# A change to a kernel

A Trainium2 kernel in Tile for eight cores. Each change is traced through the code before it is run; then its result is given, and at the end why.

## The inputs

From the reference program:

~~~python
kernel_name = 'mk_recurrent_d1_jaxref_r4_5c5fb3'
~~~

The reference program's inputs, by name, type and shape, before any split over the cores:

~~~text
L0_attn_x: bfloat16 [32, 512, 256]
L0_attn_x_proj_w: bfloat16 [64, 256]
L0_attn_dt_proj_w: bfloat16 [256, 32]
L0_attn_dt_proj_b: bfloat16 [256]
L0_attn_A_log: bfloat16 [256, 16]
L0_attn_D: bfloat16 [256]
L0_attn_x_proj_b_w: bfloat16 [64, 256]
L0_attn_dt_proj_b_w: bfloat16 [256, 32]
L0_attn_dt_proj_b_b: bfloat16 [256]
L0_attn_A_b_log: bfloat16 [256, 16]
L0_attn_D_b: bfloat16 [256]
L0_ffn_Wp1: bfloat16 [256, 128]
L0_ffn_bp1: bfloat16 [128]
L0_ffn_Wp2: bfloat16 [128, 8]
L0_ffn_bp2: bfloat16 [8]
L0_ffn_W1: bfloat16 [8, 256, 512]
L0_ffn_b1: bfloat16 [8, 512]
L0_ffn_W2: bfloat16 [8, 512, 256]
L0_ffn_b2: bfloat16 [8, 256]
L0_ffn_Wo: bfloat16 [256, 256]
L0_ffn_bo: bfloat16 [256]
~~~

## The kernel

This version passes the check below. Lines that stand in the diff are not repeated here, as marked.

~~~python
import concourse.bass as bass
import concourse.tile as tile
from concourse import mybir
from concourse.kernels.custom_comms.mesh import tile_mesh_allgather_device
F32 = mybir.dt.float32
BF = mybir.dt.bfloat16
ACTF = mybir.ActivationFunctionType
ALU = mybir.AluOpType
ET = mybir.EngineType
# ... lines 10 to 17 stand in the diff
    V, S, G, T, SY = nc.vector, nc.scalar, nc.gpsimd, nc.tensor, nc.sync
    from contextlib import ExitStack
    with ExitStack() as st:
# ... lines 21 to 194 stand in the diff
            lg = cst.tile([1, 4, 8], F32, name="lg")
# ... lines 196 to 205 stand in the diff
                b2 = cst.tile([128, 2], BF, name="b2_%d" % b)
                SY.dma_start(out=w1[:], in_=ins[Q + "W1"][bass.ds(e, 1), :, :].rearrange("e (h p) f -> p (e h) f", p=128))
                SY.dma_start(out=w2[:], in_=ins[Q + "W2"][bass.ds(e, 1), :, :].rearrange("e (h p) f -> p (e h) f", p=128))
                SY.dma_start(out=b1[:], in_=ins[Q + "b1"][bass.ds(e, 1), :].rearrange("e (h p) -> p (e h)", p=128))
# ... lines 210 to 354 stand in the diff
~~~

## The check

Each version is built for the chip and then run in the instruction-level simulator with its race detector on. The run must end, and the outputs must be finite and agree with the reference within bounds. A version can fail by a data race, a semaphore race, a deadlock, NaN or inf, wrong values, a read of memory that it has not written, or a refusal by the build. The simulator fills memory that was never written with NaN and refuses most reads of bytes that still belong to an earlier tile. Tile gives a tile its slot at its first write; tiles of one tag take their slots in the order in which the code first writes them, while other ready work may be reordered; a deadlock over slots is found when the kernel is built.

## Change 1, to the kernel above

~~~diff
--- before.py
+++ after.py
@@ -10,8 +10,16 @@
 NB, L, DI, NS, R = 4, 512, 256, 16, 32
 P = "L0_attn_"
 Q = "L0_ffn_"
+LA = 10
+SK = 6
 def input_shard_spec():
     return {"L0_attn_x": (("core_a", "core_b", "hbm"), None, None)}
+def is_b(g, k, s):
+    if g == 0 and k == 0 and s < 3:
+        return False
+    if g == 1 and k == 1 and s >= NS - 4:
+        return False
+    return s % 2 == 1
 def kernel(tc, ins, outs):
     nc = tc.nc
     x_in, out = ins[P + "x"], outs[0]
@@ -21,174 +29,221 @@
         cst = st.enter_context(tc.sbuf_pool(name="cst", bufs=1))
         big = st.enter_context(tc.sbuf_pool(name="big", bufs=2))
         wk = st.enter_context(tc.sbuf_pool(name="wk", bufs=2))
-        ap_ = st.enter_context(tc.sbuf_pool(name="ap", bufs=6))
-        hp = st.enter_context(tc.sbuf_pool(name="hp", bufs=4))
-        dgp = st.enter_context(tc.sbuf_pool(name="dgp", bufs=4))
+        ap_ = st.enter_context(tc.sbuf_pool(name="ap", bufs=LA))
+        hp = st.enter_context(tc.sbuf_pool(name="hp", bufs=6))
+        dgp = st.enter_context(tc.sbuf_pool(name="dgp", bufs=3))
+        drp = st.enter_context(tc.tile_pool(name="drp", bufs=1, space=bass.MemoryType.DRAM))
         bxp = st.enter_context(tc.psum_pool(name="bxp", bufs=2))
         yp = st.enter_context(tc.psum_pool(name="yp", bufs=1))
         mp = st.enter_context(tc.psum_pool(name="mp", bufs=2))
-        st.enter_context(tc.manual_schedule(engines={ET.PE, ET.Activation}))
+        st.enter_context(tc.manual_schedule(engines={ET.PE, ET.Activation, ET.DVE, ET.Pool}))
         def ps(shape, dt=F32):
             return mp.tile(shape, dt, name="m", tag="m")
-        xs = []
-        for g in range(2):
-            xg = big.tile([128, 8, DI], BF, name="xg")
-            for b in range(2):
-                SY.dma_start(out=xg[:, b * 4:b * 4 + 4, :], in_=x_in[g * 2 + b, :, :].rearrange("(j p) d -> p j d", p=128))
-            xs.append(xg)
-        pw = cst.tile([128, DI], BF, name="pw")
-        pbc = cst.tile([64, DI], BF, name="pbc")
-        for k, nm in enumerate(("x_proj_w", "x_proj_b_w")):
-            w = ins[P + nm]
-            S.dma_start(out=pw[k * 64:k * 64 + 32, :], in_=w[0:32, :])
-            S.dma_start(out=pw[k * 64 + 32:k * 64 + 64, :], in_=w[0:32, :])
-            S.dma_start(out=pbc[k * 32:k * 32 + 32, :], in_=w[32:64, :])
-        dtw = cst.tile([128, 2, 2, 2, R], BF, name="dtw")
+        xs = [cst.tile([128, 4, DI], BF, name="x%d" % b) for b in range(NB)]
+        def ldx(b):
+            SY.dma_start(out=xs[b][:], in_=x_in[b, :, :].rearrange("(j p) d -> p j d", p=128))
+        xl = cst.tile([4, DI], BF, name="xl")
+        pw = cst.tile([64, 2, DI], BF, name="pw")
+        dtw = cst.tile([128, 2, 2, R], BF, name="dtw")
         al = cst.tile([128, 2, 2, NS], BF, name="al")
         dsm = cst.tile([128, 2, 2, 2], BF, name="dsm")
-        for k, (a, b_, c, d_) in enumerate((("dt_proj_w", "A_log", "D", "dt_proj_b"), ("dt_proj_b_w", "A_b_log", "D_b", "dt_proj_b_b"))):
-            for dup in range(2):
-                S.dma_start(out=dtw[:, :, k, dup, :], in_=ins[P + a][:, :].rearrange("(h p) r -> p h r", p=128))
-            S.dma_start(out=al[:, :, k, :], in_=ins[P + b_][:, :].rearrange("(h p) r -> p h r", p=128))
-            S.dma_start(out=dsm[:, 0, k, :], in_=ins[P + c][:].rearrange("(h p) -> p h", p=128))
-            S.dma_start(out=dsm[:, 1, k, :], in_=ins[P + d_][:].rearrange("(h p) -> p h", p=128))
+        wp1 = cst.tile([128, 2, 128], BF, name="wp1")
+        wp2 = cst.tile([128, 8], BF, name="wp2")
+        bp1 = cst.tile([128, 1], BF, name="bp1")
+        bp2 = cst.tile([1, 8], BF, name="bp2")
+        wo = cst.tile([128, 2, DI], BF, name="wo")
+        bo = cst.tile([1, DI], BF, name="bo")
+        ldx(0)
+        S.dma_start(out=xl[:], in_=x_in[:, L - 1, :])
+        ldx(1)
+        S.dma_start(out=pw[:, 0, :], in_=ins[P + "x_proj_w"][:, :])
+        S.dma_start(out=pw[:, 1, :], in_=ins[P + "x_proj_b_w"][:, :])
+        SY.dma_start(out=wp1[:], in_=ins[Q + "Wp1"][:, :].rearrange("(h p) d -> p h d", p=128))
+        SY.dma_start(out=bp1[:], in_=ins[Q + "bp1"][:].unsqueeze(1))
+        names = (("dt_proj_w", "A_log", "D", "dt_proj_b"), ("dt_proj_b_w", "A_b_log", "D_b", "dt_proj_b_b"))
+        for k, (a, b_, c, d_) in enumerate(names):
+            SY.dma_start(out=dtw[:, :, k, :], in_=ins[P + a][:, :].rearrange("(h p) r -> p h r", p=128))
+            SY.dma_start(out=dsm[:, 1, k, :], in_=ins[P + d_][:].rearrange("(h p) -> p h", p=128))
+        SY.dma_start(out=wp2[:], in_=ins[Q + "Wp2"][:, :])
+        SY.dma_start(out=bp2[:], in_=ins[Q + "bp2"][:].unsqueeze(0))
+        for k, (a, b_, c, d_) in enumerate(names):
+            SY.dma_start(out=al[:, :, k, :], in_=ins[P + b_][:, :].rearrange("(h p) r -> p h r", p=128))
+            SY.dma_start(out=dsm[:, 0, k, :], in_=ins[P + c][:].rearrange("(h p) -> p h", p=128))
+        ldx(2)
+        ldx(3)
+        SY.dma_start(out=wo[:], in_=ins[Q + "Wo"][:, :].rearrange("(h p) d -> p h d", p=128))
+        SY.dma_start(out=bo[:], in_=ins[Q + "bo"][:].unsqueeze(0))
         ones = cst.tile([128, 128], BF, name="ones")
         ident = cst.tile([128, 128], BF, name="ident")
         identf = cst.tile([128, 128], F32, name="identf")
+        mhalf = cst.tile([128, 8], F32, name="mhalf")
+        mvx = cst.tile([128, 4, 5, 2], F32, name="mvx")
+        rsx = cst.tile([128, 4, 5], F32, name="rsx")
+        pre = cst.tile([128, 1], F32, name="pre")
         V.memset(ones[:], 1.0)
+        V.memset(mhalf[:], -0.5)
+        V.memset(mvx[:], 1.0)
+        S.activation(pre[:], mhalf[:, 0:1], ACTF.Gelu)
         G.affine_select(out=ident[:], in_=ones[:], pattern=[[1, 128]], compare_op=ALU.is_equal, fill=0.0, base=0, channel_multiplier=-1)
-        V.tensor_copy(identf[:], ident[:])
-        wo = cst.tile([128, 2, DI], BF, name="wo")
-        SY.dma_start(out=wo[:], in_=ins[Q + "Wo"][:, :].rearrange("(h p) d -> p h d", p=128))
-        bo = cst.tile([1, DI], BF, name="bo")
-        SY.dma_start(out=bo[:], in_=ins[Q + "bo"][:].unsqueeze(0))
-        wp1 = cst.tile([128, 2, 128], BF, name="wp1")
-        SY.dma_start(out=wp1[:], in_=ins[Q + "Wp1"][:, :].rearrange("(h p) d -> p h d", p=128))
-        wp2 = cst.tile([128, 8], BF, name="wp2")
-        SY.dma_start(out=wp2[:], in_=ins[Q + "Wp2"][:, :])
-        bp1 = cst.tile([128, 1], BF, name="bp1")
-        SY.dma_start(out=bp1[:], in_=ins[Q + "bp1"][:].unsqueeze(1))
-        bp2 = cst.tile([1, 8], BF, name="bp2")
-        SY.dma_start(out=bp2[:], in_=ins[Q + "bp2"][:].unsqueeze(0))
-        xl = cst.tile([4, DI], BF, name="xl")
-        SY.dma_start(out=xl[:], in_=x_in[:, L - 1, :])
-        eps = cst.tile([128, 1], F32, name="eps")
-        V.memset(eps[:], 1e-5)
+        G.tensor_copy(identf[:], ident[:])
+        def stat(xt, np_, mv):
+            bs = wk.tile([128, 6], F32, name="bs")
+            V.bn_stats(bs[:np_, :], xt)
+            V.bn_aggr(mv, bs[:np_, :])
+        def rstd(b, n):
+            v = wk.tile([128, 5], F32, name="ve")
+            V.tensor_scalar(v[:, 0:n], mvx[:, b, 0:n, 1], 1e-5, None, ALU.add)
+            G.tensor_tensor(rsx[:, b, 0:n], v[:, 0:n], mhalf[:, 0:n], ALU.pow)
+        xn = {}
+        def norm(b, j):
+            if j == 0:
+                xn[b] = wk.tile([128, 4, DI], BF, name="xn")
+            V.tensor_scalar(xn[b][:, j, :], xs[b][:, j, :], mvx[:, b, j, 0:1], rsx[:, b, j:j + 1], ALU.subtract, ALU.mult)
+        xnT = [cst.tile([128, 2, 1024], BF, name="xnT%d" % g) for g in range(2)]
+        def tpose(b, split):
+            g, o = b // 2, (b % 2) * 512
+            m = ps([128, 2, 4, 128], BF)
+            for h in range(2):
+                for j in range(4):
+                    T.transpose(m[:, h, j, :], xn[b][:, j, h * 128:h * 128 + 128], ident[:])
+            mm = m[:].rearrange("p h j t -> p h (j t)")
+            if split:
+                S.activation(xnT[g][:, 0, o:o + 512], mm[:, 0, :], ACTF.Copy)
+                V.tensor_copy(xnT[g][:, 1, o:o + 512], mm[:, 1, :])
+            else:
+                S.activation(xnT[g][:, :, o:o + 512], mm, ACTF.Copy)
+        pdT = cst.tile([128, 2, 64], BF, name="pdT")
+        pbT = cst.tile([128, 2, 64], BF, name="pbT")
+        dtwT = cst.tile([64, 2, 128], BF, name="dtwT")
+        Hh, Hl, BC = {}, {}, {}
+        BCs = [cst.tile([128, 8, 64], BF, name="BC%d" % g) for g in range(2)]
+        def hproj(b):
+            g, o = b // 2, (b % 2) * 512
+            m = ps([64, 512])
+            for h in range(2):
+                T.matmul(m[:], pdT[:, h, :], xnT[g][:, h, o:o + 512], start=(h == 0), stop=(h == 1))
+            Hh[b] = wk.tile([64, 512], BF, name="Hh")
+            Hl[b] = wk.tile([64, 512], BF, name="Hl")
+            S.activation(Hh[b][:], m[:], ACTF.Copy)
+            V.tensor_tensor(Hl[b][:], m[:], Hh[b][:], ALU.subtract)
+        def bcproj(b, eng):
+            g = b // 2
+            m = ps([128, 4, 64])
+            for j in range(4):
+                jj = (b % 2) * 4 + j
+                for h in range(2):
+                    T.matmul(m[:, j, :], xnT[g][:, h, jj * 128:jj * 128 + 128], pbT[:, h, :], start=(h == 0), stop=(h == 1))
+            o = BCs[g][:, (b % 2) * 4:(b % 2) * 4 + 4, :]
+            if eng is V:
+                V.tensor_copy(o, m[:])
+            else:
+                S.activation(o, m[:], ACTF.Copy)
+        de = [[cst.tile([128, 2, 1024], F32, name="de%d%d" % (g, k)) for k in range(2)] for g in range(2)]
+        dsf = cst.tile([128, 2, 2, 2], F32, name="dsf")
+        def softplus(b, k, h):
+            g, o = b // 2, (b % 2) * 512
+            m = ps([128, 512])
+            q = slice(k * 32, k * 32 + 32)
+            T.matmul(m[:], dtwT[q, h, :], Hh[b][q, :], start=True, stop=False, tile_position=(k * 32, 0))
+            T.matmul(m[:], dtwT[q, h, :], Hl[b][q, :], start=False, stop=True, tile_position=(k * 32, 0))
+            S.activation(de[g][k][:, h, o:o + 512], m[:], ACTF.Softplus, bias=dsf[:, 1, k, h:h + 1])
+        uT = {}
+        def uts(g, k):
+            if (g, k) not in uT:
+                uT[g, k] = big.tile([128, 8, DI], BF, name="uT", bufs=3)
+            return uT[g, k]
+        def umul(eng, g, k, h, lo, n):
+            u = wk.tile([128, 1024], BF, name="u")
+            eng.tensor_tensor(u[:, 0:n], de[g][k][:, h, lo:lo + n], xnT[g][:, h, lo:lo + n], ALU.mult)
+            return u
+        def utr(u, eng, g, k, h, lo, n):
+            c = n // 128
+            m = ps([128, 8, 128], BF)
+            for j in range(c):
+                T.transpose(m[:, j, :], u[:, j * 128:j * 128 + 128], ident[:])
+            o = uts(g, k)[:, lo // 128:lo // 128 + c, h * 128:h * 128 + 128]
+            if eng is V:
+                V.tensor_copy(o, m[:, 0:c, :])
+            else:
+                S.activation(o, m[:, 0:c, :], ACTF.Copy)
+        CTd = [drp.tile([32, 1024], BF, name="CTd%d" % g) for g in range(2)]
+        def ctrows(g):
+            ct = wk.tile([32, 1024], BF, name="ct", bufs=1)
+            for b in range(2):
+                m = ps([32, 512])
+                for h in range(2):
+                    T.matmul(m[:], pbT[:, h, 32:64], xnT[g][:, h, b * 512:b * 512 + 512], start=(h == 0), stop=(h == 1))
+                S.activation(ct[:, b * 512:b * 512 + 512], m[:], ACTF.Copy)
+                yield
+            SY.dma_start(out=CTd[g][:], in_=ct[:])
+        stat(xs[0][:, 0, :], 128, mvx[:, 0, 0, :])
+        stat(xs[0][:, 1, :], 128, mvx[:, 0, 1, :])
+        stat(xl[:], 4, mvx[:4, 0, 4, :])
+        stat(xs[0][:, 2, :], 128, mvx[:, 0, 2, :])
+        stat(xs[0][:, 3, :], 128, mvx[:, 0, 3, :])
+        rstd(0, 5)
+        for j in range(4):
+            stat(xs[1][:, j, :], 128, mvx[:, 1, j, :])
+        rstd(1, 4)
+        m = ps([128, 2, 2, 64], BF)
+        for h in range(2):
+            for k in range(2):
+                T.transpose(m[:, h, k, :], pw[:, k, h * 128:h * 128 + 128], ident[:64, :64])
+        S.activation(pdT[:].rearrange("p h (k r) -> p h k r", k=2), m[:, :, :, 0:32], ACTF.Copy)
+        for h in range(2):
+            S.activation(pbT[:, h, :].rearrange("p (q k s) -> p k q s", q=2, k=2), m[:, h, :, 32:64].rearrange("p k (q s) -> p k q s", q=2), ACTF.Copy)
+        m = ps([64, 2, 128], BF)
+        for h in range(2):
+            T.transpose(m[:, h, :], dtw[:, h].rearrange("p k r -> p (k r)"), ident[:])
+        S.activation(dtwT[:], m[:], ACTF.Copy)
+        G.tensor_copy(dsf[:, 1], dsm[:, 1])
+        wp1f = cst.tile([128, 2, 128], F32, name="wp1f")
+        G.tensor_copy(wp1f[:], wp1[:])
+        bp1f = cst.tile([128, 1], F32, name="bp1f")
+        G.tensor_copy(bp1f[:], bp1[:])
+        for j in range(4):
+            norm(0, j)
+        xln = cst.tile([4, DI], F32, name="xln")
+        V.tensor_scalar(xln[:], xl[:], mvx[:4, 0, 4, 0:1], rsx[:4, 0, 4:5], ALU.subtract, ALU.mult)
+        tpose(0, True)
+        m = ps([128, 2, 4])
+        for h in range(2):
+            T.transpose(m[:, h, :], xln[:, h * 128:h * 128 + 128], identf[:4, :4])
+        xlT = cst.tile([128, 2, 4], F32, name="xlT")
+        V.tensor_copy(xlT[:], m[:])
+        for j in range(4):
+            norm(1, j)
+        hproj(0)
+        m = ps([128, 4])
+        for h in range(2):
+            T.matmul(m[:], wp1f[:, h, :], xlT[:, h, :], start=(h == 0), stop=(h == 1))
+        gl = cst.tile([128, 4], F32, name="gl")
+        S.activation(gl[:], m[:], ACTF.Gelu, bias=bp1f[:, 0:1])
+        tpose(1, True)
+        softplus(0, 0, 0)
+        hproj(1)
+        bcproj(0, V)
+        us = [umul(V, 0, 0, 0, 0, 512)]
+        softplus(1, 0, 0)
+        softplus(0, 0, 1)
+        softplus(1, 0, 1)
+        bcproj(1, V)
         aneg = cst.tile([128, 2, 2, NS], F32, name="aneg")
         S.activation(aneg[:], al[:], ACTF.Exp)
         V.tensor_scalar(aneg[:], aneg[:], -1.0, None, ALU.mult)
-        dsf = cst.tile([128, 2, 2, 2], F32, name="dsf")
-        V.tensor_copy(dsf[:], dsm[:])
-        dsum = cst.tile([128, 2], F32, name="dsum")
-        V.tensor_tensor(dsum[:], dsf[:, 0, 0, :], dsf[:, 0, 1, :], ALU.add)
-        diagd = cst.tile([128, 2, 128], BF, name="diagd")
-        for h in range(2):
-            V.tensor_scalar(diagd[:, h, :], ident[:], dsum[:, h:h + 1], None, ALU.mult)
-        pwT = cst.tile([128, 2, 128], BF, name="pwT")
-        pbT = cst.tile([128, 2, 64], BF, name="pbT")
-        m = ps([128, 2, 256], BF)
-        for h in range(2):
-            T.transpose(m[:, h, 0:128], pw[:, h * 128:h * 128 + 128], ident[:])
-            T.transpose(m[:, h, 128:192], pbc[:, h * 128:h * 128 + 128], ident[:64, :64])
-        V.tensor_copy(pwT[:], m[:, :, 0:128])
-        V.tensor_copy(pbT[:], m[:, :, 128:192])
-        dtwT = cst.tile([128, 2, 2, 128], BF, name="dtwT")
-        V.memset(dtwT[:], 0.0)
-        m = ps([128, 2, 128], BF)
-        for h in range(2):
-            T.transpose(m[:, h, :], dtw[:, h].rearrange("p a b r -> p (a b r)"), ident[:])
-        for k in range(2):
-            V.tensor_copy(dtwT[k * 64:k * 64 + 64, k], m[k * 64:k * 64 + 64])
-        bos = cst.tile([1, DI], BF, name="bos")
-        V.tensor_scalar(bos[:], bo[:], 0.3, None, ALU.mult)
-        def layernorm(xt, n, np_, odt, pool, nm):
-            mv = pool.tile([np_, n, 2], F32, name=nm + "mv")
-            for j in range(n):
-                bs = wk.tile([np_, 6], F32, name=nm + "bs")
-                V.bn_stats(bs[:], xt[:, j, :])
-                V.bn_aggr(mv[:, j, :], bs[:])
-            rs = pool.tile([np_, n], F32, name=nm + "rs")
-            S.activation(rs[:], mv[:, :, 1], ACTF.Ln, bias=eps[:np_, 0:1])
-            S.activation(rs[:], rs[:], ACTF.Exp, scale=-0.5)
-            xn = pool.tile([np_, n, DI], odt, name=nm + "xn", bufs=1)
-            for j in range(n):
-                V.tensor_scalar(xn[:, j, :], xt[:, j, :], mv[:, j, 0:1], rs[:, j:j + 1], ALU.subtract, ALU.mult)
-            return xn
-        state = [dict() for _ in range(2)]
-        def prep(g):
-            s_ = state[g]
-            xn = layernorm(xs[g], 8, 128, BF, wk, "g")
-            s_["xn"] = xn
-            yield
-            xnT = big.tile([128, 2, 1024], BF, name="xnT")
-            s_["xnT"] = xnT
-            for b in range(2):
-                m = ps([128, 2, 4, 128], BF)
-                for h in range(2):
-                    for j in range(4):
-                        T.transpose(m[:, h, j, :], xn[:, b * 4 + j, h * 128:h * 128 + 128], ident[:])
-                S.activation(xnT[:, :, b * 512:b * 512 + 512], m[:].rearrange("p h j t -> p h (j t)"), ACTF.Copy)
-                yield
-            H = wk.tile([128, 1024], BF, name="H")
-            for b in range(2):
-                m = ps([128, 512])
-                for h in range(2):
-                    T.matmul(m[:], pwT[:, h, :], xnT[:, h, b * 512:b * 512 + 512], start=(h == 0), stop=(h == 1))
-                S.activation(H[:, b * 512:b * 512 + 512], m[:], ACTF.Copy)
-                for k in range(2):
-                    q = slice(k * 64 + 32, k * 64 + 64)
-                    V.tensor_tensor(H[q, b * 512:b * 512 + 512], m[q, :], H[q, b * 512:b * 512 + 512], ALU.subtract)
-                yield
-            BC = big.tile([128, 8, 64], BF, name="BC")
-            s_["BC"] = BC
-            m = ps([128, 8, 64])
-            for j in range(8):
-                for h in range(2):
-                    T.matmul(m[:, j, :], xnT[:, h, j * 128:j * 128 + 128], pbT[:, h, :], start=(h == 0), stop=(h == 1))
-            S.activation(BC[:], m[:], ACTF.Copy)
-            yield
-            de = big.tile([128, 2, 2, 1024], F32, name="de")
-            s_["de"] = de
-            for k in range(2):
-                for h in range(2):
-                    for b in range(2):
-                        m = ps([128, 512])
-                        T.matmul(m[:], dtwT[:, k, h, :], H[:, b * 512:b * 512 + 512], start=True, stop=True)
-                        S.activation(de[:, k, h, b * 512:b * 512 + 512], m[:], ACTF.Softplus, bias=dsf[:, 1, k, h:h + 1])
-            yield
-            uT = big.tile([128, 2, 8, DI], BF, name="uT")
-            s_["uT"] = uT
-            for k in range(2):
-                for h in range(2):
-                    u = wk.tile([128, 1024], BF, name="u")
-                    G.tensor_tensor(u[:], de[:, k, h, :], xnT[:, h, :], ALU.mult)
-                    yield
-                    m = ps([128, 8, 128], BF)
-                    for j in range(8):
-                        T.transpose(m[:, j, :], u[:, j * 128:j * 128 + 128], ident[:])
-                    S.activation(uT[:, k, :, h * 128:h * 128 + 128], m[:], ACTF.Copy)
-                    yield
+        utr(us[0], V, 0, 0, 0, 0, 512)
+        u = umul(V, 0, 0, 0, 512, 512)
+        utr(u, V, 0, 0, 0, 512, 512)
         rt = {}
-        def router():
-            wp1f = cst.tile([128, 2, 128], F32, name="wp1f")
-            V.tensor_copy(wp1f[:], wp1[:])
+        def bg0():
+            u = umul(V, 0, 0, 1, 0, 512)
+            utr(u, V, 0, 0, 1, 0, 512)
+            u = umul(V, 0, 0, 1, 512, 512)
+            utr(u, V, 0, 0, 1, 512, 512)
             wp2f = cst.tile([128, 8], F32, name="wp2f")
             V.tensor_copy(wp2f[:], wp2[:])
-            bp1f = cst.tile([128, 1], F32, name="bp1f")
-            V.tensor_copy(bp1f[:], bp1[:])
             bp2f = cst.tile([1, 8], F32, name="bp2f")
             V.tensor_copy(bp2f[:], bp2[:])
-            xln = layernorm(xl[:].unsqueeze(1), 1, 4, F32, cst, "l")
-            m = ps([128, 2, 4])
-            for h in range(2):
-                T.transpose(m[:, h, :], xln[:, 0, h * 128:h * 128 + 128], identf[:4, :4])
-            xlT = cst.tile([128, 2, 4], F32, name="xlT")
-            V.tensor_copy(xlT[:], m[:])
-            m = ps([128, 4])
-            for h in range(2):
-                T.matmul(m[:], wp1f[:, h, :], xlT[:, h, :], start=(h == 0), stop=(h == 1))
-            gl = cst.tile([128, 4], F32, name="gl")
-            S.activation(gl[:], m[:], ACTF.Gelu, bias=bp1f[:, 0:1])
             m = ps([1, 4, 8])
             for b in range(NB):
                 T.matmul(m[:, b, :], gl[:, b:b + 1], wp2f[:], start=True, stop=True)
@@ -196,10 +251,23 @@
             V.tensor_tensor(lg[:], m[:], bp2f[:].unsqueeze(1).to_broadcast([1, 4, 8]), ALU.add)
             mx = cst.tile([1, 4, 8], F32, name="mx")
             ix = cst.tile([1, 4, 8], mybir.dt.uint32, name="ix")
+            for b in range(NB):
+                V.max_with_indices(mx[:, b, :], ix[:, b, :], lg[:, b, :])
+            rt["ix"] = ix
+            V.tensor_copy(dsf[:, 0], dsm[:, 0])
+            dsum = cst.tile([128, 2], F32, name="dsum")
+            V.tensor_tensor(dsum[:], dsf[:, 0, 0, :], dsf[:, 0, 1, :], ALU.add)
+            diagd = cst.tile([128, 2, 128], BF, name="diagd")
+            for h in range(2):
+                V.tensor_scalar(diagd[:, h, :], ident[:], dsum[:, h:h + 1], None, ALU.mult)
+            rt["diagd"] = diagd
+            bos = cst.tile([1, DI], BF, name="bos")
+            V.tensor_scalar(bos[:], bo[:], 0.3, None, ALU.mult)
+            rt["bos"] = bos
+        def wload():
             rt["W"] = []
             for b in range(NB):
-                V.max_with_indices(mx[:, b, :], ix[:, b, :], lg[:, b, :])
-                e = nc.sync.value_load(ix[0:1, b, 0:1], min_val=0, max_val=7)
+                e = nc.sync.value_load(rt["ix"][0:1, b, 0:1], min_val=0, max_val=7)
                 w1 = cst.tile([128, 2, 512], BF, name="w1_%d" % b)
                 w2 = cst.tile([128, 4, DI], BF, name="w2_%d" % b)
                 b1 = cst.tile([128, 4], BF, name="b1_%d" % b)
@@ -210,145 +278,275 @@
                 SY.dma_start(out=b2[:], in_=ins[Q + "b2"][bass.ds(e, 1), :].rearrange("e (h p) -> p (e h)", p=128))
                 b1f = cst.tile([128, 4], F32, name="b1f_%d" % b)
                 b2f = cst.tile([128, 2], F32, name="b2f_%d" % b)
+                rt["W"].append((w1, w2, b1f, b2f, b1, b2))
+        hold = [False]
+        gt = [cst.tile([128, 8, DI], BF, name="gt%d" % g) for g in range(2)]
+        def background():
+            yield from ctrows(0)
+            wload()
+            for b in (2, 3):
+                for j in range(4):
+                    stat(xs[b][:, j, :], 128, mvx[:, b, j, :])
+                    if j % 2:
+                        yield
+                rstd(b, 4)
+            yield
+            for b in (2, 3):
+                yield
+                for j in range(4):
+                    norm(b, j)
+                yield
+                yield
+                tpose(b, False)
+                yield
+                hproj_late(b)
+                yield
+            yield from spl()
+            for b in (2, 3):
+                bcproj(b, S)
+                yield
+            yield from ctrows(1)
+            for g, k in ((0, 1), (1, 0)):
+                yield from late_u(g, k)
+            yield from ffn()
+            while (0, 1) not in state_done:
+                yield
+            yield from late_u(1, 1)
+        Hlate = {}
+        def hproj_late(b):
+            hproj(b)
+        def spl():
+            hold[0] = True
+            todo = [(b, 1, h) for b in (0, 1) for h in range(2)] + [(b, k, h) for k in range(2) for b in (2, 3) for h in range(2)]
+            n = 0
+            for t in todo:
+                softplus(*t)
+                n += 1
+                if n % 2 == 0:
+                    yield
+            hold[0] = False
+        def late_u(g, k):
+            for h in range(2):
+                u = umul(G, g, k, h, 0, 1024)
+                yield
+                yield
+                utr(u, S, g, k, h, 0, 1024)
+                yield
+        def ffn():
+            for (w1, w2, b1f, b2f, b1, b2) in rt["W"]:
                 G.tensor_copy(b1f[:], b1[:])
                 G.tensor_scalar(b2f[:], b2[:], 0.3, 1.0, ALU.mult, ALU.mult)
-                rt["W"].append((w1, w2, b1f, b2f))
             yield
-        def ffn(g):
-            s_ = state[g]
-            xnT, xn = s_["xnT"], s_["xn"]
-            gt = big.tile([128, 8, DI], BF, name="gt", bufs=1)
-            s_["gt"] = gt
-            h1 = wk.tile([128, 2, 4, 512], BF, name="h1", bufs=1)
-            rr = wk.tile([128, 2, 2, 512], BF, name="rr", bufs=1)
-            th = wk.tile([128, 512], F32, name="th")
-            for b in range(2):
-                w1, w2, b1f, b2f = rt["W"][g * 2 + b]
+            hold[0] = True
+            rrs = {}
+            for b in range(NB):
+                g, o = b // 2, (b % 2) * 512
+                w1, w2, b1f, b2f = rt["W"][b][:4]
+                h1 = wk.tile([128, 4, 512], BF, name="h1")
                 for f in range(4):
                     m = ps([128, 512])
                     for h in range(2):
-                        T.matmul(m[:], w1[:, h, f * 128:f * 128 + 128], xnT[:, h, b * 512:b * 512 + 512], start=(h == 0), stop=(h == 1))
-                    S.activation(h1[:, b, f, :], m[:], ACTF.Gelu, bias=b1f[:, f:f + 1])
-            yield
-            for b in range(2):
-                w1, w2, b1f, b2f = rt["W"][g * 2 + b]
+                        T.matmul(m[:], w1[:, h, f * 128:f * 128 + 128], xnT[g][:, h, o:o + 512], start=(h == 0), stop=(h == 1))
+                    S.activation(h1[:, f, :], m[:], ACTF.Gelu, bias=b1f[:, f:f + 1])
+                    if f % 2:
+                        yield
+                rr = wk.tile([128, 2, 512], BF, name="rr", bufs=4)
+                rrs[b] = rr
+                if b == NB - 1:
+                    hold[0] = False
                 for q in range(2):
                     m = ps([128, 512])
                     for f in range(4):
-                        T.matmul(m[:], w2[:, f, q * 128:q * 128 + 128], h1[:, b, f, :], start=(f == 0), stop=(f == 3))
-                    S.activation(rr[:, b, q, :], m[:], ACTF.Identity, scale=0.3, bias=b2f[:, q:q + 1])
+                        T.matmul(m[:], w2[:, f, q * 128:q * 128 + 128], h1[:, f, :], start=(f == 0), stop=(f == 3))
+                    S.activation(rr[:, q, :], m[:], ACTF.Identity, scale=0.3, bias=b2f[:, q:q + 1])
+                    if b == NB - 1:
+                        yield
+            yield
+            for b in range(NB):
+                g = b // 2
+                for i in range(2):
+                    m = ps([128, 2, DI])
+                    for jj in range(2):
+                        j = i * 2 + jj
+                        for q in range(2):
+                            T.matmul(m[:, jj, :], rrs[b][:, q, j * 128:j * 128 + 128], wo[:, q, :], start=(jj == 0 and q == 0), stop=False)
+                        T.matmul(m[:, jj, :], ones[0:1, :], rt["bos"][:], start=False, stop=False)
+                        for h in range(2):
+                            t0 = ((b % 2) * 4 + j) * 128
+                            T.matmul(m[:, jj, h * 128:h * 128 + 128], xnT[g][:, h, t0:t0 + 128], ident[:], start=False, stop=(jj == 1 and h == 1))
+                    mm = m[:].rearrange("p a d -> p (a d)")
+                    th = wk.tile([128, 512], BF, name="th")
+                    zb = wk.tile([128, 512], BF, name="zb")
+                    S.activation(th[:], mm, ACTF.Tanh, scale=0.5)
+                    S.activation(zb[:], mm, ACTF.Copy)
                     yield
-            for i in range(4):
-                b, j = i // 2, (i % 2) * 2
-                m = ps([128, 2, DI])
-                for jj in range(2):
-                    for q in range(2):
-                        T.matmul(m[:, jj, :], rr[:, b, q, (j + jj) * 128:(j + jj) * 128 + 128], wo[:, q, :], start=(jj == 0 and q == 0), stop=False)
-                    T.matmul(m[:, jj, :], ones[0:1, :], bos[:], start=False, stop=False)
-                    for h in range(2):
-                        t0 = (b * 4 + j + jj) * 128
-                        T.matmul(m[:, jj, h * 128:h * 128 + 128], xnT[:, h, t0:t0 + 128], ident[:], start=False, stop=(jj == 1 and h == 1))
-                th = wk.tile([128, 512], F32, name="th")
-                S.activation(th[:], m[:].rearrange("p a d -> p (a d)"), ACTF.Tanh, scale=0.5)
-                V.scalar_tensor_tensor(gt[:, i * 2:i * 2 + 2, :].rearrange("p a d -> p (a d)"), th[:], 1.0, m[:].rearrange("p a d -> p (a d)"), ALU.add, ALU.mult)
-                yield
-        def diags(g, k, s):
-            BC = state[g]["BC"]
+                    q_ = (b % 2) * 4 + i * 2
+                    go = gt[g][:, q_:q_ + 2, :].rearrange("p a d -> p (a d)")
+                    G.tensor_tensor(th[:], th[:], zb[:], ALU.mult)
+                    G.tensor_tensor(go, th[:], zb[:], ALU.add)
+                    yield
+        units = [(g, k, s, h) for g in range(2) for k in range(2) for s in range(NS) for h in range(2)]
+        n = len(units)
+        steps = [(i, (0, 1)) for i in range(n - SK)] + [(i, (b,)) for b in range(2) for i in range(n - SK, n)]
+        NSTEP = len(steps)
+        state_done = set()
+        a_t, bx_t, h_t, hT_t, pr_t, dg, cbt, ys = {}, {}, {}, {}, {}, {}, {}, {}
+        ep = [0]
+        def exp():
+            i = ep[0]
+            g, k, s, h = units[i]
+            a_t[i] = ap_.tile([128, 1024], BF, name="a")
+            S.activation(a_t[i][:], de[g][k][:, h, :], ACTF.Exp, scale=aneg[:, h, k, s:s + 1])
+            ep[0] += 1
+        def pump(i, most):
+            c = 0
+            while ep[0] < n and ep[0] <= i + 1:
+                exp()
+                c += 1
+            if hold[0]:
+                return
+            while ep[0] < n and ep[0] < i + LA and c < most:
+                exp()
+                c += 1
+        def dgs(i):
+            if i >= n or units[i][:3] in dg:
+                return
+            g, k, s = units[i][:3]
             o = []
             for q in range(2):
-                d = dgp.tile([128, 8, 128], BF, name="dg%d" % q)
-                c = k * 32 + q * 16 + s
-                G.affine_select(out=d[:], in_=BC[:, :, c:c + 1].to_broadcast([128, 8, 128]), pattern=[[0, 8], [1, 128]], compare_op=ALU.is_equal, fill=0.0, base=0, channel_multiplier=-1)
+                if q and is_b(g, k, s):
+                    cb = dgp.tile([128, 1024], BF, name="cb")
+                    SY.dma_start(out=cb[:], in_=CTd[g][k * 16 + s:k * 16 + s + 1, :].to_broadcast([128, 1024]))
+                    o.append(cb)
+                    continue
+                d = dgp.tile([128, 8, 128], BF, name="dg%d" % q, bufs=4 if q == 0 else 3)
+                c = q * 32 + k * 16 + s
+                G.affine_select(out=d[:], in_=BCs[g][:, :, c:c + 1].to_broadcast([128, 8, 128]), pattern=[[0, 8], [1, 128]], compare_op=ALU.is_equal, fill=0.0, base=0, channel_multiplier=-1)
                 o.append(d)
-            return o
-        def main(g, bg):
-            s_ = state[g]
-            de, uT, xnT = s_["de"], s_["uT"], s_["xnT"]
-            ys = [yp.tile([128, 2, DI], F32, name="y%d" % i) for i in range(4)]
-            for i in range(4):
+            dg[g, k, s] = o
+        def bx(si, b):
+            if si >= NSTEP:
+                return
+            i, bs = steps[si]
+            if b not in bs:
+                return
+            g, k, s, h = units[i]
+            m = bxp.tile([128, 512], F32, name="bx")
+            bx_t[i, b] = m
+            for j in range(4):
+                T.matmul(m[:, j * 128:j * 128 + 128], uT[g, k][:, b * 4 + j, h * 128:h * 128 + 128], dg[g, k, s][0][:, b * 4 + j, :], start=True, stop=True)
+        def scan(si, b):
+            i, bs = steps[si]
+            g, k, s, h = units[i]
+            if b == bs[0]:
+                h_t[si] = hp.tile([128, 1024], BF, name="h")
+            sl = slice(b * 512, b * 512 + 512)
+            o, a, x = h_t[si][:, sl], a_t[i][:, sl], bx_t[i, b][:]
+            if k:
+                o, a, x = o[:, ::-1], a[:, ::-1], x[:, ::-1]
+            V.tensor_tensor_scan(o, a, x, 0.0, ALU.mult, ALU.add)
+        def tr(si, b):
+            i, bs = steps[si]
+            if is_b(*units[i][:3]):
+                return
+            if b == bs[0]:
+                hT_t[si] = ps([128, 8, 128], BF)
+            for j in range(4):
+                jj = b * 4 + j
+                T.transpose(hT_t[si][:, jj, :], h_t[si][:, jj * 128:jj * 128 + 128], ident[:])
+        def post(si):
+            i, bs = steps[si]
+            g, k, s, h = units[i]
+            if is_b(g, k, s):
+                p = hp.tile([128, 1024], BF, name="pr", bufs=3)
+                G.tensor_tensor(p[:], h_t[si][:], dg[g, k, s][1][:], ALU.mult)
+                pr_t[si] = p
+            else:
+                lo, hi = bs[0] * 4, bs[-1] * 4 + 4
+                t = hp.tile([128, 8, 128], BF, name="hT", bufs=4)
+                S.activation(t[:, lo:hi, :], hT_t[si][:, lo:hi, :], ACTF.Copy)
+                hT_t[si] = t
+        def yinit(g, b):
+            for i in (2 * b, 2 * b + 1):
+                ys[g, i] = yp.tile([128, 2, DI], F32, name="y%d" % i)
                 for jj in range(2):
                     for h in range(2):
                         t0 = (i * 2 + jj) * 128
-                        T.matmul(ys[i][:, jj, h * 128:h * 128 + 128], xnT[:, h, t0:t0 + 128], diagd[:, h, :], start=(jj == 0 and h == 0), stop=False)
-            units = [(k, s, h) for k in range(2) for s in range(NS) for h in range(2)]
-            n = len(units)
-            a_t, bx_t, h_t, hT_t, dg = {}, {}, {}, {}, {}
-            def exp(i):
-                if i < n:
-                    k, s, h = units[i]
-                    a_t[i] = ap_.tile([128, 1024], F32, name="a")
-                    S.activation(a_t[i][:], de[:, k, h, :], ACTF.Exp, scale=aneg[:, h, k, s:s + 1])
-            def dgs(i):
-                if i < n and (units[i][0], units[i][1]) not in dg:
-                    dg[units[i][:2]] = diags(g, *units[i][:2])
-            def bx(i, b):
-                if i < n:
-                    k, s, h = units[i]
-                    m = bxp.tile([128, 512], F32, name="bx")
-                    bx_t[i, b] = m
-                    for j in range(4):
-                        T.matmul(m[:, j * 128:j * 128 + 128], uT[:, k, b * 4 + j, h * 128:h * 128 + 128], dg[k, s][0][:, b * 4 + j, :], start=True, stop=True)
-            def scan(i, b):
-                k, s, h = units[i]
-                if b == 0:
-                    h_t[i] = hp.tile([128, 1024], BF, name="h")
-                sl = slice(b * 512, b * 512 + 512)
-                o, a, x = h_t[i][:, sl], a_t[i][:, sl], bx_t[i, b][:]
-                if k:
-                    o, a, x = o[:, ::-1], a[:, ::-1], x[:, ::-1]
-                V.tensor_tensor_scan(o, a, x, 0.0, ALU.mult, ALU.add)
-            def tr(i, b):
-                if b == 0:
-                    hT_t[i] = ps([128, 8, 128], BF)
-                for j in range(4):
-                    jj = b * 4 + j
-                    T.transpose(hT_t[i][:, jj, :], h_t[i][:, jj * 128:jj * 128 + 128], ident[:])
-            def evac(i):
-                t = hp.tile([128, 8, 128], BF, name="hT")
-                S.activation(t[:], hT_t[i][:], ACTF.Copy)
-                hT_t[i] = t
-            def cm(i, b):
-                if i < 0:
-                    return
-                k, s, h = units[i]
-                for j in range(4):
-                    jj = b * 4 + j
-                    T.matmul(ys[jj // 2][:, jj % 2, h * 128:h * 128 + 128], dg[k, s][1][:, jj, :], hT_t[i][:, jj, :], start=False, stop=(i == n - 1 and jj % 2 == 1))
-            for q in range(4):
-                exp(q)
-                dgs(q)
-            bx(0, 0)
-            bx(0, 1)
-            for i in range(n):
-                dgs(i + 4)
-                exp(i + 4)
-                for b in range(2):
-                    scan(i, b)
-                for b in range(2):
-                    bx(i + 1, b)
-                    tr(i, b)
-                    cm(i - 1, b)
-                evac(i)
-                if i >= 2:
-                    next(bg, None)
-            cm(n - 1, 0)
-            cm(n - 1, 1)
-            for _ in bg:
-                pass
-            og = big.tile([128, 8, DI], BF, name="og", bufs=1)
-            for i in range(4):
-                tmp = wk.tile([128, 2, DI], F32, name="tmp")
-                V.scalar_tensor_tensor(tmp[:].rearrange("p a d -> p (a d)"), ys[i][:].rearrange("p a d -> p (a d)"), 0.5, s_["gt"][:, i * 2:i * 2 + 2, :].rearrange("p a d -> p (a d)"), ALU.mult, ALU.mult)
-                V.tensor_tensor(og[:, i * 2:i * 2 + 2, :], tmp[:], xs[g][:, i * 2:i * 2 + 2, :], ALU.add)
+                        T.matmul(ys[g, i][:, jj, h * 128:h * 128 + 128], xnT[g][:, h, t0:t0 + 128], rt["diagd"][:, h, :], start=(jj == 0 and h == 0), stop=False)
+        ufirst = {0: 0, 1: n // 2}
+        ulast = {0: n // 2 - 1, 1: n - 1}
+        def cm(si, b):
+            if si < 0:
+                return
+            i, bs = steps[si]
+            if b not in bs:
+                return
+            g, k, s, h = units[i]
+            if i == ufirst[g]:
+                yinit(g, b)
+            for j in range(4):
+                jj = b * 4 + j
+                o = ys[g, jj // 2][:, jj % 2, h * 128:h * 128 + 128]
+                stop = (i == ulast[g] and jj % 2 == 1)
+                if is_b(g, k, s):
+                    T.matmul(o, pr_t[si][:, jj * 128:jj * 128 + 128], ident[:], start=False, stop=stop)
+                else:
+                    T.matmul(o, dg[g, k, s][1][:, jj, :], hT_t[si][:, jj, :], start=False, stop=stop)
+        def final(g, i, eng):
+            b, j0 = g * 2 + i // 2, (i % 2) * 2
+            tmp = wk.tile([128, 512], F32, name="tmp")
+            V.scalar_tensor_tensor(tmp[:], ys[g, i][:].rearrange("p a d -> p (a d)"), 0.5, gt[g][:, i * 2:i * 2 + 2, :].rearrange("p a d -> p (a d)"), ALU.mult, ALU.mult)
+            og = wk.tile([128, 512], BF, name="og", bufs=4)
+            eng.tensor_tensor(og[:], tmp[:], xs[b][:, j0:j0 + 2, :].rearrange("p a d -> p (a d)"), ALU.add)
+            return og
+        def gather(g, i, og):
+            b, j0 = g * 2 + i // 2, (i % 2) * 2
+            ev = wk.tile([128, 8, 512], BF, name="ev")
+            tile_mesh_allgather_device(tc, ev[:], og[:], "R p f -> S p R f", replica_groups=[list(range(8))])
+            for hf in range(2):
+                SY.dma_start(out=out[:, :, :].rearrange("(r q) (j p) d -> q j p r d", q=4, p=128)[b, j0 + hf], in_=ev[:, :, hf * 256:hf * 256 + 256])
+        exp()
+        exp()
+        dgs(0)
+        dgs(2)
+        bx(0, 0)
+        bx(0, 1)
+        bg = background()
+        post_ops = {}
+        for si in range(NSTEP):
+            i, bs = steps[si]
+            dgs(i + 4)
+            pump(i, 2)
+            for b in bs:
+                scan(si, b)
+            if si == 0:
+                bg0()
+            for f in post_ops.pop(si, []):
+                f()
             for b in range(2):
-                ev = big.tile([128, 8, 1024], BF, name="ev", bufs=1)
-                tile_mesh_allgather_device(tc, ev[:], og[:, b * 4:b * 4 + 4, :].rearrange("p a d -> p (a d)"), "R p f -> S p R f", replica_groups=[list(range(8))])
-                for r in range(8):
-                    (SY if r % 2 else SY).dma_start(out=out[r * 4 + g * 2 + b, :, :].rearrange("(j p) d -> p j d", p=128), in_=ev[:, r, :].rearrange("p (j d) -> p j d", d=DI))
-        def chain(*gs):
-            for q in gs:
-                yield from q
-        for _ in prep(0):
-            pass
-        main(0, chain(router(), ffn(0), prep(1)))
-        main(1, chain(ffn(1)))
+                bx(si + 1, b)
+                if b in bs:
+                    tr(si, b)
+                cm(si - 2, b)
+            post(si)
+            if i == ulast[0]:
+                state_done.add((0, 1))
+                fin = {}
+                for q in range(4):
+                    post_ops.setdefault(si + 3, []).append(lambda q=q: fin.__setitem__(q, final(0, q, G)))
+                    post_ops.setdefault(si + 6 + 3 * q, []).append(lambda q=q: gather(0, q, fin[q]))
+            if len(bs) == 1 and i == n - 1 and bs[0] == 0:
+                fin1 = {}
+                for q in range(2):
+                    post_ops.setdefault(si + 3, []).append(lambda q=q: fin1.__setitem__(q, final(1, q, V)))
+                    post_ops.setdefault(si + 4 + q, []).append(lambda q=q: gather(1, q, fin1[q]))
+            if si >= 1:
+                next(bg, None)
+        for si in (NSTEP, NSTEP + 1):
+            for b in range(2):
+                cm(si - 2, b)
+        for f in [f for k in sorted(post_ops) for f in post_ops[k]]:
+            f()
+        fin2 = [final(1, q, V) for q in (2, 3)]
+        for q in (2, 3):
+            gather(1, q, fin2[q - 2])
~~~

### Trace

1. Hunks, in order.
 - Constants `LA = 10`, `SK = 6` and the rule `is_b`.
 - Pools: `ap` 10, `hp` 6, `dgp` 3, a DRAM pool `drp`; DVE and Pool join the manual schedule.
 - Setup: per-batch `x%d`, `pw`, `dtw`, `mvx`/`rsx`; rstd by `ALU.pow` on Pool; helpers `tpose`, `hproj`, `bcproj`, `softplus`, `umul`, `utr`, `ctrows`, the last filling DRAM tile `CTd`.
 - Router's logits and `max_with_indices` move into `bg0`, weight loads into `wload`.
 - Background generator: `ctrows(0)`, `wload`, late batches, `late_u`, `ffn`.
 - Main loop: one run of 128 units, `cb` broadcast loads for odd s, `pr` products, skewed `cm`, delayed finals and gathers.

2. PSUM banks. `bxp` has one tag with 2 slots, `yp` has four tags with 1, `mp` has tag "m" with 2: 2 + 4 + 2 = 8 banks. The largest "m" tile is `[128, 8, 128]` BF, 2048 bytes, one bank. This closes.

3. Does SBUF still fit? Bytes per partition, with 32-byte padding:
 - `cst`: x 8192, xnT 8192, de 4 x 8192 = 32768, expert weights 4 x 4224 = 16896, gt 8192, BC 2048, the rest about 10400; about 86688.
 - `big`: uT 3 x 4096 = 12288.
 - `wk`: stats 128, xn 4096, Hh and Hl 4096, u 4096, ct 2048, h1 8192, rr 8192, th and zb 4096, tmp 4096, og 4096, ev 16384; 59520.
 - `ap`: 10 x 2048 = 20480. `hp`: 12288 + 6144 + 8192 = 26624. `dgp`: cb 6144, dg0 8192, dg1 6144; 20480.
 - Total 226080. The Trainium skill's SBUF page gives 224 KiB active (229376) and about 208 KiB (212992) after the DMA-descriptor scratch.
 The sum fits the first figure and not the second. No printed DMA is issued from GpSimd, but whether the build still reserves that scratch is not printed. This stays open as a possible build refusal.

4. Pool operands. `G.tensor_tensor(rsx[...], v[...], mhalf[...], ALU.pow)` has only SBUF operands, all written (`V.memset(mhalf[:], -0.5)`). `mvx` is set to 1.0, so partitions 4 to 127 of column 4 are finite. In `post` the Pool multiply takes `h_t` and `cb`, both in SBUF. In `ffn`, `th` and `zb` are SBUF copies made by ScalarE. No Pool operand is in PSUM.

5. Who writes `CTd[0]` before its first read? The writer is the last line of `ctrows`: `SY.dma_start(out=CTd[g][:], in_=ct[:])`, reached after two yields. The generator is driven only by `if si >= 1: next(bg, None)` at the end of each step.
 - si = 1: `ctrows(0)`, b = 0, yield.
 - si = 2: b = 1, yield.
 - si = 3: the DMA into `CTd[0]` is issued.
 The reader is `in_=CTd[g][k * 16 + s:k * 16 + s + 1, :].to_broadcast([128, 1024])` in `dgs`, taken when `q and is_b(g, k, s)`.
 Units run with h innermost: 0 and 1 are s = 0, 2 and 3 are s = 1, 4 and 5 are s = 2, 6 and 7 are s = 3.
 Before the loop, `dgs(0)` and `dgs(2)` give s = 0 and 1; at si = 0, `dgs(4)` gives s = 2. All three are excluded by `g == 0 and k == 0 and s < 3`.
 At si = 1, `dgs(5)` finds its key present. At si = 2, `dgs(6)` is (0, 0, 3, 0); `is_b(0, 0, 3)` passes both exclusions and returns `3 % 2 == 1`, true. The load of row 3 is therefore traced at the head of step 2, one full step before the write of step 3.

6. Could an automatic dependency repair that order? The dependency comes from the order of accesses in the code. The read comes first, so the later DMA is a write after a read and must wait for it. No other line writes `CTd`. Row 3 is read unwritten; the resulting `cb` would feed `G.tensor_tensor(p[:], h_t[si][:], dg[g, k, s][1][:], ALU.mult)`.

7. Is `CTd[1]` in time? Counting resumptions, number k at si = k:
 - 1 and 2 are `ctrows(0)`; 3 to 6 the stats; 7 the lone yield.
 - 8 to 12 batch 2; 13 to 17 batch 3; 18 to 23 `spl`.
 - 24 and 25 `bcproj`; 26 and 27 `ctrows(1)`; 28 writes `CTd[1]`.
 The first reader for g = 1 is s = 1, unit 66, through `dgs(i + 4)` at si = 62. This one closes.

8. Is `uT[0, 1]` in time? `late_u(0, 1)` starts in resumption 28: `umul` for h = 0 at 28, `utr` at 30; `umul` for h = 1 at 31, `utr` at 33. `bx(si + 1, b)` at si = 31 takes unit 32, h = 0, written at 30. At si = 32 it takes unit 33, (0, 1, 0, 1), and reads columns 128 to 255 of `uT[0, 1]`. Those are written by resumption 33, at the end of step 33. This is a second read ahead of its write, in SBUF, feeding a matmul.

9. Hold and `exp`. `hold[0]` is set at si = 18, when `ep` is at most 18 + 10 = 28, below unit 32, so no `de` of k = 1 is read before `spl`. The flag clears in resumption 24, after every softplus. This closes.

10. Router order. `bg0` runs inside si = 0 and sets `rt["ix"]`, `rt["diagd"]` and `rt["bos"]`. `wload` runs in resumption 3; the first `yinit` comes at si = 2 through `cm(0, b)`. Both find their names written.

11. y banks between groups. Group 1's `yinit` is in `cm` for unit 64, called at si = 66. `final(0, q, G)` is placed at step 63 + 3 = 66 and runs before that step's `cm`. The readers precede the rewrite, so the single slots turn over.

12. Weighing. Step 5 is fixed by code order on every schedule: the row-3 load of `CTd[0]` precedes the only write. Step 8 repeats the fault for `uT[0, 1]`. Step 3 would come earlier, as a refusal for space, if the 16 KiB scratch is held back; that rests on a limit the printed lines do not settle. The forecast is a read of memory never written, first met at the `cb` load of s = 3, with a space refusal as the main alternative.

Verdict before the run: it reads memory that it has not written, or goes out of bounds (chance of passing: 5 in 100).

### Result

The version was refused by the build.

~~~text
ValueError: Not enough space for pool "dgp" with 20 kb per partition, max_allocated=0 in MemoryType.SB. There was 7.0625 kb per partition left
Pool allocated at kernel.py:43
~~~

## Trying a fix

Step 3 left this open: `dgp` asks 20480 bytes, 7232 remain, so 13248 must go. Trimming `LA`, `h1` and `ev` frees it. Steps 5 and 8 name two late writes, mended by draining `ctrows(0)` early; two slots of `Hh`/`Hl` would also block `hproj(2)` before `spl`.

~~~diff
--- before.py
+++ after.py
@@ -11,5 +11,5 @@
 P = "L0_attn_"
 Q = "L0_ffn_"
-LA = 10
+LA = 7
 SK = 6
 def input_shard_spec():
@@ -123,6 +123,6 @@
             for h in range(2):
                 T.matmul(m[:], pdT[:, h, :], xnT[g][:, h, o:o + 512], start=(h == 0), stop=(h == 1))
-            Hh[b] = wk.tile([64, 512], BF, name="Hh")
-            Hl[b] = wk.tile([64, 512], BF, name="Hl")
+            Hh[b] = wk.tile([64, 512], BF, name="Hh", bufs=4)
+            Hl[b] = wk.tile([64, 512], BF, name="Hl", bufs=4)
             S.activation(Hh[b][:], m[:], ACTF.Copy)
             V.tensor_tensor(Hl[b][:], m[:], Hh[b][:], ALU.subtract)
@@ -283,5 +283,4 @@
         gt = [cst.tile([128, 8, DI], BF, name="gt%d" % g) for g in range(2)]
         def background():
-            yield from ctrows(0)
             wload()
             for b in (2, 3):
@@ -343,5 +342,5 @@
                 g, o = b // 2, (b % 2) * 512
                 w1, w2, b1f, b2f = rt["W"][b][:4]
-                h1 = wk.tile([128, 4, 512], BF, name="h1")
+                h1 = wk.tile([128, 4, 512], BF, name="h1", bufs=1)
                 for f in range(4):
                     m = ps([128, 512])
@@ -420,5 +419,5 @@
                     o.append(cb)
                     continue
-                d = dgp.tile([128, 8, 128], BF, name="dg%d" % q, bufs=4 if q == 0 else 3)
+                d = dgp.tile([128, 8, 128], BF, name="dg%d" % q, bufs=3 if q == 0 else 4)
                 c = q * 32 + k * 16 + s
                 G.affine_select(out=d[:], in_=BCs[g][:, :, c:c + 1].to_broadcast([128, 8, 128]), pattern=[[0, 8], [1, 128]], compare_op=ALU.is_equal, fill=0.0, base=0, channel_multiplier=-1)
@@ -502,5 +501,5 @@
         def gather(g, i, og):
             b, j0 = g * 2 + i // 2, (i % 2) * 2
-            ev = wk.tile([128, 8, 512], BF, name="ev")
+            ev = wk.tile([128, 8, 512], BF, name="ev", bufs=1)
             tile_mesh_allgather_device(tc, ev[:], og[:], "R p f -> S p R f", replica_groups=[list(range(8))])
             for hf in range(2):
@@ -512,4 +511,6 @@
         bx(0, 0)
         bx(0, 1)
+        for _ in ctrows(0):
+            pass
         bg = background()
         post_ops = {}
~~~

The cuts free 6144 + 4096 + 8192 bytes and `Hh`/`Hl` take 4096: 14336 net against 13248, leaving 1088. `CTd[0]` is written before step 0, and the last `utr` of `uT[0, 1]` moves from step 33 to 31, before its read at 32. Swapping slots between `dg0` and `dg1` keeps 20480 bytes and puts every reader before its slot's next write. The Pool `pow` and eight gathers under the manual schedule remain untested, so passing is about even. Chance of passing: 55 in 100.

The patched version passed the check.

The run confirms that the patched version fits and passes; it was not run on a chip. It cures the space fault by shrinking buffers, and no run tested the other hunks alone. It gives up part of the `exp` lead (`LA` 7), the second `h1` and `ev` slots, and the spreading of `ctrows(0)` over early steps. For `CTd[0]` alone, excluding s = 3 in `is_b` would also put the write first in code order.

## Why change 1 failed

The rule that decides is on the Trainium skill's SBUF page: of 224 KiB active per partition, about 208 are usable once the descriptor scratch is held back. What `dgp` found left agrees with that limit to within 160 bytes of the trace's own sums. Before the change the pools stayed within it, with no `cb` or `pr` tile. `ap` did not cause the growth: its six F32 slots took 24576 bytes, and the ten BF slots take 20480.

On a chip. The build refuses this version, so no program exists and nothing reaches a chip.

The trace in hindsight. Step 3 had the answer and left it open. Its total of 226080 exceeds about 208 KiB by about 13 KB, yet it set that aside with "No printed DMA is issued from GpSimd, but whether the build still reserves that scratch is not printed". The SBUF page it cites gives the usable size without any such condition. Step 12 then ranked a run-time read above a refusal that, if real, precedes every run.

Steps 5 and 8 were not reached, so not run. By recount both hold in code order, and the patched version has neither: with `ctrows(0)` drained before the loop, everything behind it in the generator comes two resumptions earlier.

Step 3 counts the bytes of the two slots each of `Hh` and `Hl`, but no step set those slots against their readers. `hproj_late(2)` in resumption 12 writes a third pair while `softplus(0, 1, h)` in `spl`, from resumption 18, still has to read the first. With ACT and PE kept in code order that is a deadlock over slots, also found at the build. The four slots in the patched version hold all four pairs.

To carry over. When a change enlarges SBUF pools, compare the sum over all pools open at the same time with the usable 208 KiB or so per partition on trn2, not the 224 KiB active. Such a sum clearly above it, as here by about 13 KB, is a build refusal that ranks before any run-time fault.
